# A change to a kernel

A Trainium2 kernel in raw Bass. Each change is traced through the code before it is run; then its result is given, and at the end why.

## The inputs

From the reference program:

~~~python
kernel_name = 'mk_flamingo_gated_d2_seqx_r8_5b5477'
~~~

The reference program's inputs, by name, type and shape:

~~~text
x: float32 [32, 128, 128]
ctx_1024: float32 [32, 128, 128]
mask_Bx1xSxS2_ik1: int32 [32, 1, 128, 128]
g_xattn: float32 [2]
g_ffn: float32 [2]
L0_ffn_Wg: float32 [128, 8]
L0_ffn_W1: float32 [8, 128, 512]
L0_ffn_b1: float32 [8, 512]
L0_ffn_W2: float32 [8, 512, 128]
L0_ffn_b2: float32 [8, 128]
L1_xattn_igate_w: float32 [8, 384]
L1_xattn_igate_b: float32 [8]
L1_xattn_fgate_w: float32 [8, 384]
L1_xattn_fgate_b: float32 [8]
L1_xattn_ln_scale: float32 [128]
L1_ffn_expert_tokens: float32 [8, 128]
L1_ffn_W1: float32 [8, 128, 512]
L1_ffn_b1: float32 [8, 512]
L1_ffn_W2: float32 [8, 512, 512]
L1_ffn_b2: float32 [8, 512]
L1_ffn_W3: float32 [8, 512, 128]
L1_ffn_b3: float32 [8, 128]
~~~

## The kernel

This version passes the check below. Parts that the changes do not touch are left out, as marked.

~~~python
import concourse.bass as bass
from concourse import mybir
from contextlib import ExitStack
F32 = mybir.dt.float32
F32R = mybir.dt.float32r
BF16 = mybir.dt.bfloat16
I32 = mybir.dt.int32
U32 = mybir.dt.uint32
ALU = mybir.AluOpType
ACT = mybir.ActivationFunctionType
AX = mybir.AxisListType
P = 128
B = 32
E = 8
# ... lines 15 to 18 left out
TOPK = 2
NT = TOPK * B + E
# ... lines 21 to 24 left out
CF_ID, CF_UPI, CF_IOTA, CF_P, CF_E, CF_THR, CF_J, CF_U, CF_W = 0, 128, 256, 384, 385, 641, 897, 969, 1041
CB_ID, CB_UPS, CB_ONE, CB_TRI, CB_SEL, CB_T, CB_SELM, CB_W = 0, 128, 256, 384, 512, 544, 608, 616
def constants():
    import numpy as np
    p = np.arange(P)
    cf = np.zeros((P, CF_W), np.float32)
    cf[:, CF_ID:CF_ID + P] = np.eye(P)
    cf[:, CF_UPI:CF_UPI + P] = p[:, None] <= p[None, :]
    cf[:, CF_IOTA:CF_IOTA + P] = p
    cf[:, CF_P] = p
    cf[:, CF_E:CF_E + E * B] = np.repeat(np.arange(E), B)
    cf[:, CF_THR:CF_THR + E * B] = np.tile(np.arange(B) * P, E)
    cf[:, CF_J:CF_J + NT] = np.arange(NT)
    cf[:, CF_U:CF_U + NT] = (np.arange(NT) - (NT - 1)) * P + p[:, None]
    cb = np.zeros((P, CB_W), np.float32)
    cb[:, CB_ID:CB_ID + P] = np.eye(P)
    cb[:, CB_UPS:CB_UPS + P] = p[:, None] < p[None, :]
    cb[:, CB_ONE:CB_ONE + P] = 1
    cb[:, CB_TRI:CB_TRI + P] = np.where(p[:, None] <= p[None, :], 0, -1e30)
    cb[:, CB_SEL:CB_SEL + 32] = (p[:, None] % 32 == np.arange(32)) & (p[:, None] < 96)
    cb[:, CB_T:CB_T + TOPK * B] = np.arange(TOPK * B) + 1
    cb[:, CB_SELM:CB_SELM + 8] = -((p[:, None] % 8 == np.arange(8)) & (p[:, None] % 64 < 24)).astype(np.float32)
    return cf, cb
def wait(eng, sem, value):
    if not isinstance(value, int) or value > 0:
        eng.wait_ge(sem, value)
def wait_apart(eng, sem, value, fence):
    if not isinstance(value, int) or value > 0:
        eng.wait_ge(sem, value)
        fence(eng)
class Chain:
    def __init__(self, eng, sem, i, per):
        self.eng, self.sem, self.base, self.per, self.n = eng, sem, i * (per or 0), per, 0
    def __call__(self, ins, fence=None):
        self.n += 1
        ins.then_inc(self.sem, 1)
        if fence is None:
            self.eng.wait_ge(self.sem, self.base + self.n)
        else:
            wait_apart(self.eng, self.sem, self.base + self.n, fence)
    def step(self, ins, fence=None):
        self.n += 1
        ins.then_inc(self.sem, 1)
        yield
        if fence is None:
            self.eng.wait_ge(self.sem, self.base + self.n)
        else:
            wait_apart(self.eng, self.sem, self.base + self.n, fence)
# ... lines 73 to 77 left out
def skewed(eng, n, stages, unroll=2, slots=2):
    groups = [st if isinstance(st, list) else [st] for st in stages]
    leads = [lead for group in groups for lead, _ in group]
# ... lines 81 to 98 left out
def build(nc, cf_d, cb_d, x_d, ctx_d, mask_d, gx_d, gf_d, wg0_d, w01_d, b01_d, w02_d, b02_d, igw_d,
# ... lines 100 to 103 left out
    y_d = [dram(f"results{l}", ((NT + TOPK * B) * P, P)) for l in range(2)]
    keep = ExitStack()
    def sb(stack, name, shape, dt=F32):
        return stack.enter_context(nc.sbuf_tensor(name, shape, dt))
    def ps(stack, name, shape=(P, 512), dt=F32):
        return stack.enter_context(nc.psum_tensor(name, list(shape), dt))
    def sem(stack, name):
        return stack.enter_context(nc.semaphore(name))
    cf = sb(keep, "cf", [P, CF_W])
    cb = sb(keep, "cb", [P, CB_W], BF16)
# ... lines 114 to 128 left out
    dst = sb(keep, "dst", [P, NT], I32)
    src = sb(keep, "src", [P, NT], I32)
    texp = sb(keep, "texp", [P, NT], I32)
# ... lines 132 to 136 left out
    def gfence(g):
        fences[1] = (fences[1] + 1) % 32
        g.tensor_tensor(junk[1][:, fences[1]:fences[1] + 1], half[:], half[:], ALU.mult)
    ident = cf[:, CF_ID:CF_ID + P]
    identb = cb[:, CB_ID:CB_ID + P]
    identb4 = identb.unsqueeze(1).broadcast_to([P, 4, P])
# ... lines 143 to 145 left out
    s_w, s_small = sem(keep, "weights_in"), sem(keep, "small_in")
    with ExitStack() as st:
# ... lines 148 to 150 left out
        s_c, s_gt, s_b = [sem(st, n) for n in ("const_in", "gates_in", "bias_in")]
        s_bt, s_t = sem(st, "bias_turned"), sem(st, "tanh_done")
        with nc.Block() as block:
            @block.sync
            def _(sp):
                sp.dma_start(cf[:], cf_d).then_inc(s_c, 16)
                sp.dma_start(cbf[:], cb_d).then_inc(s_c, 16)
                for n, bd in enumerate((b01_d, b11_d, b12_d)):
                    sp.dma_start(braw[n * E * FC:(n + 1) * E * FC, :], bd.rearrange("e (c p) -> (e c) p", p=P)).then_inc(s_b, 16)
                for to, row, arrived in ((gts[:, 0:2], gx_d, s_gt), (gts[:, 2:4], gf_d, s_gt), (lnsc[:], lns_d, s_gt),
                                         (gbias[:, 0, :], igb_d, s_small), (gbias[:, 1, :], fgb_d, s_small)):
                    sp.dma_start(to, row.rearrange("(a n) -> a n", a=1).broadcast_to([P, row.shape[0]])).then_inc(arrived, 16)
                sp.dma_start(wr[0][:], wg0_d).then_inc(s_gt, 16)
                for to, bd in zip(bout, (b02_d, b13_d)):
                    sp.dma_start(to[:], bd.rearrange("e d -> (e d)").rearrange("(a n) -> a n", a=1).broadcast_to([P, E * P])).then_inc(s_w, 16)
            @block.scalar
            def _(act):
                with nc.allow_non_contiguous_dma(reason="small weights, transposed on the way in"):
                    act.dma_start(wr[1][:], tok_d.rearrange("e d -> d e")).then_inc(s_small, 16)
                    for r in range(3):
                        act.dma_start(wgate[:, r, 0:NH1], igw_d[:, r * P:(r + 1) * P].rearrange("h d -> d h")).then_inc(s_small, 16)
                        act.dma_start(wgate[:, r, NH1:], fgw_d[:, r * P:(r + 1) * P].rearrange("h d -> d h")).then_inc(s_small, 16)
                act.wait_ge(s_gt, 4 * 16)
                nc.scalar.activation(gts[:], gts[:], ACT.Tanh).then_inc(s_t, 1)
            @block.gpsimd
            def _(g):
                g.memset(half[:], -0.5)
                g.memset(none[:], 0)
            @block.tensor
            def _(pe):
                pe.wait_ge(s_c, 32)
                pe.wait_ge(s_b, 3 * 16)
                nc.tensor.transpose(pb[:, 0:3 * E * FC], braw[:], ident[0:3 * E * FC, 0:3 * E * FC]).then_inc(s_bt, 1)
            @block.vector
            def _(v):
                v.wait_ge(s_c, 32)
                v.tensor_copy(cb[:], cbf[:])
                v.wait_ge(s_bt, 1)
                v.tensor_copy(bT[:], pb[:, 0:3 * E * FC])
                v.wait_ge(s_t, 1)
                v.tensor_scalar(lnsc[:], lnsc[:], gts[:, 1:2], None, ALU.mult)
    def router_pe_dve(st, l):
# ... lines 193 to 199 left out
        for n in ("xn_ready", "xn_t", "xnT_ready", "score_mm", "score_read", "rt_step"):
            o[n] = sem(st, n + str(l))
        o["stored"] = [sem(st, f"xn_stored{l}{k}") for k in range(2)]
# ... lines 203 to 240 left out
    with ExitStack() as st:
# ... lines 242 to 278 left out
        s = {n: sem(st, n + "A") for n in names}
        s_in = [sem(st, f"tile_in{k}") for k in range(2)]
        with nc.Block() as block:
            @block.sync
            def _(sp):
                def load(i, k, h):
                    wait(sp, s["mask_bits"], i - 1)
                    sp.dma_start(xs[:, bass.ds(i, 1), :], x_d[bass.ds(i, 1), :, :].rearrange("a s d -> s a d")).then_inc(s_in[k], 16)
                    sp.dma_start(cx[:, bass.ds(i, 1), :], ctx_d[bass.ds(i, 1), :, :].rearrange("a s d -> s a d")).then_inc(s_in[k], 16)
                    sp.dma_start(mk[:, k, :], mask_d[bass.ds(i, 1), :, :, :].rearrange("a b q k -> (a b q) k")).then_inc(s_in[k], 16)
                    if isinstance(i, int) and i == 4:
                        sp.dma_start(w01, w01_d.rearrange("e d f -> d e f")).then_inc(s_w, 16)
                        for e in range(E):
                            sp.dma_start(w02[:, e], w02_d[e].rearrange("(c p) d -> p c d", p=P)).then_inc(s_w, 16)
                skewed(sp, B, [(5, load), (-4, sp_xn(sp, o, 0))])
                for k in range(2):
                    sp.wait_ge(o["stored"][k], 16 * B // 2)
                sp.wait_ge(s_w, 16 * (3 + E))
                sp.wait_ge(s_small, 16 * 9)
            @block.gpsimd
            def _(g):
# ... lines 300 to 330 left out
            def _(v):
                v.wait_ge(s["init_done"], 1)
                def norm1(i, k, h):
# ... lines 334 to 348 left out
                    yield from ch.step(v.tensor_scalar(anyk[:, k, 1:2], anyk[:, k, 0:1], BIG, None, ALU.mult))
                    ch.end()
                def query(i, k, h):
                    v.wait_ge(s["rstd1"], i + 1)
                    wait(v, s["qk_t"], 2 * i - 2)
                    v.tensor_scalar(mb[:, bass.ds(i, 1), :].rearrange("p a k -> p (a k)"), nz[:, k, :], 1.0, anyk[:, k, 1:2],
                                    ALU.subtract, ALU.mult).then_inc(s["mask_ready"], 1)
                    ch = Chain(v, s["q_step"], i, 5)
                    yield from ch.step(v.tensor_tensor(rs[:, k, :], rs[:, k, :], anyk[:, k, 0:1], ALU.mult))
                    yield from ch.step(v.tensor_scalar(qn[:], xs[:, bass.ds(i, 1), :].rearrange("p a d -> p (a d)"), mv[:, k, 0:1], rs[:, k, :],
                                       ALU.subtract, ALU.mult))
                    q = qn[:].rearrange("p (h d) -> p h d", d=DH0)
                    r = qr[:].rearrange("p (h d) -> p h d", d=DH0)
                    yield from ch.step(v.tensor_copy(qx[:, k, :, 0:24].rearrange("p h (n d) -> p h n d", n=3), q.unsqueeze(2).broadcast_to([P, NH0, 3, DH0])))
                    yield from ch.step(v.tensor_tensor(r, q, qx[:, k, :, 0:8], ALU.subtract))
                    yield from ch.step(v.tensor_copy(qx[:, k, :, 24:40].rearrange("p h (n d) -> p h n d", n=2), r.unsqueeze(2).broadcast_to([P, NH0, 2, DH0])))
# ... lines 365 to 381 left out
                def attended(i, k, h):
# ... lines 383 to 386 left out
                    for a in range(2):
                        last = v.tensor_tensor(at[:].rearrange("p (a t b) d -> p a b t d", a=2, b=2)[:, a],
                                               ov[:, 8 * a:8 * a + 8, 0:DH0].rearrange("p (b t) d -> p b t d", b=2),
                                               rd[:, 8 * a:8 * a + 8].rearrange("p (b t) -> p b t", b=2).unsqueeze(3).broadcast_to([P, 2, 4, DH0]), ALU.mult)
# ... lines 391 to 395 left out
                    yield from ch.step(v.scalar_tensor_tensor(xv, at[:].rearrange("p h d -> p (h d)"), gts[:, 0:1], xv, ALU.mult, ALU.add), vfence)
# ... lines 397 to 400 left out
                def norm2(i, k, h):
# ... lines 402 to 404 left out
                    v.tensor_scalar(o["xn"][:, k, :], xs[:, bass.ds(i, 1), :].rearrange("p a d -> p (a d)"), mvb[:, k, 0:1],
                                    rsb[:, k, :], ALU.subtract, ALU.mult).then_inc(o["xn_ready"], 1)
                skewed(v, B, [[(0, maxima), (2, query), (-6, dve_top(v, o)), (3, norm1), (-3, attended)], (-4, norm2)])
            @block.scalar
            def _(act):
                def operand(n, i, k):
                    act.wait_ge(s["qk_t"], 2 * i + n + 1)
                    wait(act, s["s2_done"], 4 * i - 12)
                    nc.scalar.activation((qT, kT)[n][:, k].rearrange("p a b -> p (a b)"), pqk[:], ACT.Copy).then_inc(s["qk_ready"], 1)
                def max_rows(i, k, h):
                    act.wait_ge(s["m_t"], i + 1)
                    wait(act, s["s2_done"], 4 * i - 4)
                    nc.scalar.activation(mT[:, k % 2, :], pqk[:, 0:P], ACT.Copy).then_inc(s["mT_ready"], 1)
                def exps(i, k, h):
                    for g in range(4):
                        act.wait_ge(s["s2_done"], 4 * i + g + 1)
                        if g == 0:
                            wait(act, s["av_done"], i - 1)
                        nc.scalar.activation(pr[:, k % 2, g, :], p2[g % 2][:], ACT.Exp, scale=float(DH0) ** -0.5).then_inc(s["exp_done"], 1)
                def weighted(i, k, h):
                    act.wait_ge(s["av_done"], i + 1)
                    wait(act, s["out_t"], i - 1)
                    nc.scalar.activation(ao[:, k % 2, :], po[:], ACT.Copy).then_inc(s["ao_ready"], 1)
                skewed(act, B, [(1, lambda i, k, h: operand(0, i, k)), (1, lambda i, k, h: operand(1, i, k)), (-1, exps),
                                (-5, act_xnT(act, o)), (-2, weighted), (0, max_rows)], unroll=4, slots=4)
            @block.tensor
            def _(pe):
                mm = nc.tensor.matmul
                def first(i, k, h):
                    pe.wait_ge(s["qk_ready"], 2 * i + 2)
                    pe.wait_ge(s["mask_ready"], i + 1)
                    for g in range(4):
                        wait(pe, s["max_done"], 4 * i + g - 1)
                        mm(p1[g % 2][:].rearrange("p (t k) -> p t k", t=4), identb,
                           mb[:, bass.ds(i, 1), :].broadcast_to([P, 4, P]), start=True, stop=True)
                        rows = slice(HR * (g % 2), HR * (g % 2) + HR)
# ... lines 441 to 447 left out
                    if n == 0:
                        wait(pe, s["mT_ready"], i - 1)
                    x = (qx, kx)[n]
                    for t in range(8):
                        last = nc.tensor.transpose(pqk[:, t * P:(t + 1) * P], x[:, k % 2, 2 * t:2 * t + 2, :].rearrange("p h d -> p (h d)"), identb)
                    last.then_inc(s["qk_t"], 1)
                def turn_m(i, k, h):
                    pe.wait_ge(s["m_ready"], i + 1)
                    pe.wait_ge(s["qk_ready"], min(2 * i + 4, 2 * B) if isinstance(i, int) else 2 * i + 4)
                    nc.tensor.transpose(pqk[:, 0:P], m3[:].rearrange("p g t -> p (g t)"), identb).then_inc(s["m_t"], 1)
                def second(i, k, h):
                    pe.wait_ge(s["mT_ready"], i + 1)
                    for g in range(4):
                        wait(pe, s["exp_done"], 4 * i + g - 1)
                        mm(p2[g % 2][:].rearrange("p (t k) -> p t k", t=4), mb[:, bass.ds(i, 1), :].rearrange("p a k -> p (a k)"),
                           identb4, start=True, stop=True)
                        rows = slice(HR * (g % 2), HR * (g % 2) + HR)
                        for t in range(4):
                            to = p2[g % 2][:, t * P:(t + 1) * P]
                            j = 4 * (g // 2) + t
                            mm(to, kT[rows, k, j, :], qT[rows, k, j, :], start=False, stop=False, skip_group_check=True)
                            last = mm(to, cb[rows, CB_SELM + j:CB_SELM + j + 1].broadcast_to([HR, P]), mT[rows, k % 2, :],
                                      start=False, stop=True, skip_group_check=True)
                        last.then_inc(s["s2_done"], 1)
                def weigh(i, k, h):
                    pe.wait_ge(s["exp_done"], 4 * i + 4)
                    pe.wait_ge(s["vx_ready"], i + 1)
                    wait(pe, s["ao_ready"], i)
                    for g in range(4):
                        for t in range(4):
                            last = mm(po[32 * t:32 * t + 32, g * P:(g + 1) * P], vx[:, k % 2, head_of(g, t), :],
                                      pr[:, k % 2, g, t * P:(t + 1) * P], start=True, stop=True)
                    last.then_inc(s["av_done"], 1)
                def turn_out(i, k, h):
                    pe.wait_ge(s["ao_ready"], i + 1)
                    wait(pe, s["o_read"], i)
                    for g in range(4):
                        last = nc.tensor.transpose(pv[:, g * P:(g + 1) * P], ao[:, k % 2, g * P:(g + 1) * P], ident)
                    last.then_inc(s["out_t"], 1)
                skewed(pe, B, [(-6, pe_score(pe, o, 0)), (-3, turn_out), (1, lambda i, k, h: turn(0, i, k)), (0, first),
                               (1, lambda i, k, h: turn(1, i, k)), (-1, second), (-5, pe_xnT(pe, o)), (-2, weigh), (0, turn_m)],
                       unroll=4, slots=4)
    if UPTO == "A":
        return keep
    def route(l):
        with ExitStack() as st:
            def t(name, shape, dt=F32):
                return sb(st, f"{name}_r{l}", shape, dt)
            one = t("one", [P, E * B])
            oh = [t("oh0", [P, E, B]), t("oh1", [P, E, B])]
            sel = t("sel", [P, E, B], BF16)
            pre = t("pre", [P, E, B])
            tot = t("tot", [P, E, B])
            run = t("run", [P, E, B])
            exc = t("exc", [P, E, B])
            cmp = t("cmp", [P, E, B])
            cnt, nte, end, off = [t(n, [P, E]) for n in ("cnt", "nte", "end", "off")]
            slf = t("slf", [P, B, 2])
            slot = t("slot", [P, B, 2], I32)
            dsti = t("dsti", [P, NT], I32)
            unused = t("unused", [P, NT])
            hi = t("hi", [P, B, 2], I32)
            lo = t("lo", [P, B, 2], I32)
            hif, lof = t("hif", [P, B, 2]), t("lof", [P, B, 2])
            cmpj = t("cmpj", [P, NT, E])
            tef = t("tef", [P, NT])
            H = B // 2
            ohlo2 = t("ohlo", [P, 2, H, P], BF16)
            ohhi2 = t("ohhi", [P, 2, H, NT], BF16)
            rhs2 = t("rhs", [P, 2, H, 2, NT], BF16)
# ... lines 518 to 525 stand in the diff
                @block.tensor
                def _(pe):
                    pe.wait_ge(s_sel, 1)
                    se = sel[:].rearrange("p e t -> p (e t)")
                    nc.tensor.matmul(pp[:, 0:E * B], cb[:, CB_UPS:CB_UPS + P], se, start=True, stop=True)
                    nc.tensor.matmul(pt[:, 0:E * B], cb[:, CB_ONE:CB_ONE + P], se, start=True, stop=True).then_inc(s_pre, 1)
                    for part in range(TOPK * B // H):
                        pe.wait_ge(s_rhs, part + 1)
                        pe.wait_ge(s_tok, part + 1)
                        for m in range(H):
# ... lines 536 to 541 stand in the diff
                        act.wait_ge(s_wx, 1)
                        nc.scalar.activation(wx[:], wx[:], ACT.Exp).then_inc(s_we, 1)
                    for part in range(TOPK * B // H):
                        act.wait_ge(s_hi, part + 1)
                        nc.scalar.activation(rhs2[:, part % 2, :, 1, :], ohhi2[:, part % 2], ACT.Copy, scale=cf[:, CF_P:CF_P + 1]).then_inc(s_tok, 1)
                @block.vector
                def _(v):
                    ch = Chain(v, s_st, 0, None)
                    tt, ts = v.tensor_tensor, v.tensor_scalar
                    eb = cf[:, CF_E:CF_E + E * B].rearrange("p (e t) -> p e t", e=E)
                    for k in range(2):
                        ch(tt(oh[k][:], topi[:, :, k].unsqueeze(1).broadcast_to([P, E, B]), eb, ALU.is_equal))
                    tt(sel[:], oh[0][:], oh[1][:], ALU.add).then_inc(s_sel, 1)
                    if l == 0:
                        tt(wx[:], topv[:, :, 1], topv[:, :, 0], ALU.subtract).then_inc(s_wx, 1)
                        v.wait_ge(s_we, 1)
                        ch(ts(wt[:, :, 1], wx[:], 1.0, None, ALU.add))
                        ch(v.reciprocal(wt[:, :, 0], wt[:, :, 1]))
                        ch(tt(wt[:, :, 1], wx[:], wt[:, :, 0], ALU.mult))
                        ch(ts(wt[:].rearrange("p t k -> p (t k)"), wt[:].rearrange("p t k -> p (t k)"), gts[:, 2:3], None, ALU.mult))
                    else:
                        ch(v.memset(wt[:], 1.0 / TOPK))
                        ch(ts(wt[:].rearrange("p t k -> p (t k)"), wt[:].rearrange("p t k -> p (t k)"), gts[:, 3:4], None, ALU.mult))
                    ch(v.memset(one[:], 1.0))
                    v.wait_ge(s_pre, 1)
                    ch(v.tensor_copy(pre[:].rearrange("p e t -> p (e t)"), pp[:, 0:E * B]))
                    ch(v.tensor_copy(tot[:].rearrange("p e t -> p (e t)"), pt[:, 0:E * B]))
                    ch(v.tensor_tensor_scan(run[:].rearrange("p e t -> p (e t)"), one[:], tot[:].rearrange("p e t -> p (e t)"),
                                            0.0, ALU.mult, ALU.add))
                    ch(tt(exc[:], run[:], tot[:], ALU.subtract))
                    ch(tt(cnt[:], run[:, :, B - 1], exc[:, :, 0], ALU.subtract))
                    ch(tt(cmp[:], cnt[:].unsqueeze(2).broadcast_to([P, E, B]),
                          cf[:, CF_THR:CF_THR + E * B].rearrange("p (e t) -> p e t", e=E), ALU.is_gt))
                    ch(v.tensor_reduce(nte[:], cmp[:], AX.X, ALU.add))
                    ch(v.tensor_tensor_scan(end[:], one[:, 0:E], nte[:], 0.0, ALU.mult, ALU.add))
                    ch(tt(off[:], end[:], nte[:], ALU.subtract))
                    ch(v.scalar_tensor_tensor(off[:], off[:], float(P), exc[:, :, 0], ALU.mult, ALU.subtract))
                    ch(tt(pre[:], pre[:], exc[:], ALU.add))
                    ch(tt(pre[:], pre[:], off[:].unsqueeze(2).broadcast_to([P, E, B]), ALU.add))
                    for k in range(2):
                        ch(tt(oh[k][:], oh[k][:], pre[:], ALU.mult))
                        ch(v.tensor_reduce(slf[:, :, k], oh[k][:].rearrange("p e t -> p t e"), AX.X, ALU.add))
# ... lines 584 to 609 stand in the diff
                    ch(ts(unused[:], srcf[:], 0.0, None, ALU.is_equal))
                    ch(tt(unused[:], unused[:], cf[:, CF_U:CF_U + NT], ALU.mult))
                    ch(tt(unused[:], unused[:], srcf[:], ALU.add))
                    ch(ts(unused[:], unused[:], float((NT - 1) * P), None, ALU.add))
                    ch(v.tensor_copy(dst[:], unused[:]))
                    ch(ts(srcf[:], srcf[:], float(-P), 0.0, ALU.add, ALU.max))
                    ch(v.tensor_copy(dsti[:], srcf[:]))
                    ch(ts(src[:], dsti[:], 8, 7, ALU.arith_shift_right, ALU.logical_shift_left))
                    ch(ts(dsti[:], dsti[:], P - 1, None, ALU.bitwise_and))
                    ch(tt(src[:], src[:], dsti[:], ALU.bitwise_or))
                    ch.end()
    route(0)
    if UPTO == "R":
        return keep
    def experts(l, hidden, w_out, fn, layer0, loads=()):
        L = len(hidden)
        with ExitStack() as st:
            ix, iy = sb(st, f"ix_f{l}", [P, 2], I32), sb(st, f"iy_f{l}", [P, 2], I32)
            xg = sb(st, f"xg_f{l}", [P, 2, P])
            act_in = [sb(st, f"in{n}_f{l}", [P, 2, (F if n else P)]) for n in range(L + 1)]
            mats = hidden + [(w_out, FC)]
            cols = [F] * L + [P]
            wb = [sb(st, f"w{n}_f{l}", [P, 2, c * cols[n]]) for n, (_, c) in enumerate(mats)]
            bb = [sb(st, f"b{n}_f{l}", [P, 2, FC]) for n in range(L)] + [sb(st, f"b{L}_f{l}", [P, 2, P])]
            y = sb(st, f"y_f{l}", [P, 2, P])
            ptr = ps(st, f"pt_f{l}")
            pmm = [ps(st, f"pm{n}_f{l}") for n in range(L + 1)]
            s_g = [sem(st, f"gathered{k}_f{l}") for k in range(2)]
            s_o = [sem(st, f"stored{k}_f{l}") for k in range(2)]
            s_ix, s_t = sem(st, f"index_ready_f{l}"), sem(st, f"turned_f{l}")
            s_ld = sem(st, f"loaded_f{l}") if loads else None
            s_in = [sem(st, f"input_ready{n}_f{l}") for n in range(L + 1)]
            s_w = [sem(st, f"weights_ready{n}_f{l}") for n in range(L + 1)]
            s_m = [sem(st, f"product{n}_f{l}") for n in range(L + 1)]
            s_y = sem(st, f"result_ready_f{l}")
            with nc.Block() as block:
                @block.gpsimd
                def _(g):
                    def gather(i, k, h):
                        wait(g, s_t, i - 1)
                        g.tensor_tensor(ix[:, k:k + 1], src[:, bass.ds(i, 1)], none[:], ALU.add).then_inc(s_ix, 1)
                        wait_apart(g, s_ix, i + 1, gfence)
                        g.indirect_dma_start(xg[:, k, :], None, xn_d[l], bass.IndirectOffsetOnAxis(ix[:, k:k + 1], axis=0)).then_inc(s_g[k], 16)
                    def scatter(i, k, h):
                        wait_apart(g, s_y, 2 * i + 2, gfence)
                        g.indirect_dma_start(y_d[l], bass.IndirectOffsetOnAxis(iy[:, k:k + 1], axis=0), y[:, k, :], None).then_inc(s_o[k], 16)
                    skewed(g, NT, [(L + 2, gather), (-1, scatter)])
                    for k in range(2):
                        g.wait_ge(s_o[k], 16 * NT // 2)
                @block.tensor
                def _(pe):
                    mm = nc.tensor.matmul
                    def turn(i, k, h):
                        pe.wait_ge(s_g[k], 16 * (h + 1))
                        wait(pe, s_in[0], i)
                        nc.tensor.transpose(ptr[:, 0:P], xg[:, k, :], ident).then_inc(s_t, 1)
                    def layer(n):
                        chunks = hidden[n][1]
                        def stage(i, k, h):
                            pe.wait_ge(s_in[n], i + 1)
                            pe.wait_ge(s_w[n], i + 1)
                            wait(pe, s_in[n + 1], i)
                            for f in range(FC):
                                to = pmm[n][:, f * P:(f + 1) * P]
                                for c in range(chunks):
                                    last = mm(to, wb[n][:, k, c * F + f * P:c * F + (f + 1) * P], act_in[n][:, k, c * P:(c + 1) * P],
                                              start=c == 0, stop=c == chunks - 1)
                            last.then_inc(s_m[n], 1)
                        return stage
# ... lines 679 to 686 left out
                    skewed(pe, NT, [(L + 1, turn)] + [(L - n, layer(n)) for n in range(L)] + [(0, output)], unroll=4)
                @block.scalar
                def _(act):
                    def activate(n):
                        def stage(i, k, h):
                            act.wait_ge(s_m[n], i + 1)
                            wait(act, s_m[n + 1], i - 1)
                            for f in range(FC):
                                last = nc.scalar.activation(act_in[n + 1][:, k, f * P:(f + 1) * P], pmm[n][:, f * P:(f + 1) * P], fn,
                                                            bias=bb[n][:, k, f:f + 1])
                            last.then_inc(s_in[n + 1], 1)
                        return stage
                    skewed(act, NT, [(L - n, activate(n)) for n in range(L)])
                @block.vector
                def _(v):
# ... lines 702 to 724 left out
                    skewed(v, NT, [(L + 1, inputs)] + [(L - n + 1, weights(n)) for n in range(L + 1)] + [(0, result)], unroll=4)
                @block.sync
                def _(sp):
                    for to, frm in loads:
                        sp.dma_start(to, frm).then_inc(s_ld, 16)
                    if loads:
                        sp.wait_ge(s_ld, 16 * len(loads))
# ... lines 732 to 742 left out
    with ExitStack() as st:
        yg = sb(st, "yg_b", [P, 2, TOPK, P])
# ... lines 745 to 750 left out
        s_ctx = sem(st, "ctx_copied_b")
        pT, pG = ps(st, "pT_b"), ps(st, "pG_b")
        names = ("x_added", "norm_step", "var_ready", "rstd_ready", "xn_ready", "turned", "xT_ready", "gates_mm", "gates_read", "w_in")
        s = {n: sem(st, n + "_b") for n in names}
        s_g = [sem(st, f"y_in{k}_b") for k in range(2)]
        with nc.Block() as block:
            @block.sync
            def _(sp):
                sp.dma_start(w11, w11_d.rearrange("e d f -> d e f")).then_inc(s["w_in"], 16)
                for e in range(E):
                    sp.dma_start(w13[:, e], w13_d[e].rearrange("(c p) d -> p c d", p=P)).then_inc(s["w_in"], 16)
                def load(i, k, h):
                    wait(sp, s["x_added"], i - 1)
                    sp.dma_start(yg[:, k], y_d[0][bass.ds(NT * P + i * (TOPK * P), TOPK * P), :].rearrange("(n p) d -> p n d", n=TOPK)).then_inc(s_g[k], 16)
                skewed(sp, B, [(2, load)])
                sp.wait_ge(s["w_in"], 16 * (E + 1))
            @block.gpsimd
            def _(g):
                def root(i, k, h):
                    g.wait_ge(s["var_ready"], i + 1)
                    mo = mvx[:, bass.ds(i, 1), :].rearrange("p a n -> p (a n)")
                    g.tensor_tensor(mo[:, 1:2], mv[:, k, 1:2], half[:], ALU.pow)
                    g.tensor_copy(mo[:, 0:1], mv[:, k, 0:1]).then_inc(s["rstd_ready"], 1)
                skewed(g, B, [(1, root)])
            @block.vector
            def _(v):
                def combine(i, k, h):
# ... lines 778 to 781 left out
                    yield from ch.step(v.scalar_tensor_tensor(tmp[:], yg[:, k, 0, :], wv[:, 0:1], xv, ALU.mult, ALU.add))
                    v.scalar_tensor_tensor(xv, yg[:, k, 1, :], wv[:, 1:2], tmp[:], ALU.mult, ALU.add).then_inc(s["x_added"], 1)
# ... lines 784 to 790 left out
                def normed(i, k, h):
# ... lines 792 to 794 left out
                    v.tensor_scalar(xn[:, k, :], xs[:, bass.ds(i, 1), :].rearrange("p a d -> p (a d)"), mo[:, 0:1], mo[:, 1:2],
                                    ALU.subtract, ALU.mult).then_inc(s["xn_ready"], 1)
# ... lines 797 to 809 left out
            def _(pe):
                def turn(i, k, h):
                    pe.wait_ge(s["xn_ready"], i + 1)
                    pe.wait_ge(s_ctx, i + 1)
                    wait(pe, s["xT_ready"], i)
                    nc.tensor.transpose(pT[:, 0:P], xn[:, k, :], ident)
                    nc.tensor.transpose(pT[:, P:2 * P], cT_in[:, k, :], ident).then_inc(s["turned"], 1)
                def gate(i, k, h):
                    pe.wait_ge(s["xT_ready"], i + 1)
                    wait(pe, s["gates_read"], i)
                    for r in range(3):
                        last = nc.tensor.matmul(pG[:, 0:2 * NH1], xT[:, k, min(r, 1), :], wgate[:, r, :], start=r == 0, stop=r == 2)
                    last.then_inc(s["gates_mm"], 1)
                skewed(pe, B, [(-1, turn), (-2, gate)])
            @block.scalar
            def _(act):
                def context(i, k, h):
                    wait(act, s["turned"], i - 1)
                    nc.scalar.activation(cT_in[:, k, :], cx[:, bass.ds(i, 1), :].rearrange("p a d -> p (a d)"), ACT.Copy).then_inc(s_ctx, 1)
                skewed(act, B, [(0, context)])
    with ExitStack() as st:
        def t(name, shape=(P, B * NH1), dt=F32):
            return sb(st, name + "_g", list(shape), dt)
        ig, fg, ab, l1, mn, lf, cs, a, ac, nac, mm_ = [t(n) for n in ("ig", "fg", "ab", "l1", "mn", "lf", "cs", "a", "ac", "nac", "mm")]
# ... lines 834 to 841 left out
        s = {n: sem(st, n + "_g") for n in names}
        with nc.Block() as block:
            @block.scalar
            def _(act):
                act.wait_ge(s["abs_ready"], 1)
                nc.scalar.activation(l1[:], ab[:], ACT.Exp, scale=-1.0).then_inc(s["exp_done"], 1)
                act.wait_ge(s["exp_done"], 1)
                nc.scalar.activation(l1[:], l1[:], ACT.Ln, bias=1.0).then_inc(s["exp_done"], 1)
                act.wait_ge(s["m_ready"], 1)
                nc.scalar.activation(enm[:].rearrange("p b h -> p (b h)"), mm_[:], ACT.Exp, scale=-1.0).then_inc(s["exp_done"], 1)
            @block.vector
            def _(v):
                ch = Chain(v, s["step"], 0, None)
                tt = v.tensor_tensor
                bh = lambda x: x[:].rearrange("p (b h) -> p b h", b=B)
                bb = lambda n: gbias[:, n, :].unsqueeze(1).broadcast_to([P, B, NH1])
                ch(tt(bh(fg), gall[:, 1], bb(1), ALU.add))
                v.scalar_tensor_tensor(ab[:], fg[:], -1.0, fg[:], ALU.mult, ALU.max).then_inc(s["abs_ready"], 1)
                ch(tt(bh(ig), gall[:, 0], bb(0), ALU.add))
# ... lines 861 to 863 left out
                tt(lf[:], mn[:], l1[:], ALU.subtract).then_inc(s["lf_ready"], 1)
                v.wait_ge(s["pe_done"], 1)
                ch(v.tensor_copy(cs[:], pcs[:, 0:B * NH1]))
                tt(a[:], ig[:], cs[:], ALU.subtract).then_inc(s["a_ready"], 1)
                v.wait_ge(s["pe_done"], 2)
                for n in range(2):
                    v.tensor_tensor_scan(AT[:, n, :], one[:], paT[:, n * P:(n + 1) * P], -3e38, ALU.mult, ALU.max).then_inc(s["AT_ready"], 1)
                v.wait_ge(s["pe_done"], 3)
                ch(v.tensor_copy(ac[:], pAc[:, 0:B * NH1]))
                tt(mm_[:], cs[:], ac[:], ALU.add).then_inc(s["m_ready"], 1)
                ch(v.tensor_scalar(nac[:], ac[:], -1.0, None, ALU.mult))
                for x, to in ((a, parts), (nac, nparts)):
                    g4 = lambda y: y[:].rearrange("p (g c) -> p g c", c=4 * NH1)
                    ch(v.tensor_copy(to[:, :, 0, :], g4(x)))
                    ch(tt(g4(res), g4(x), to[:, :, 0, :], ALU.subtract))
                    ch(v.tensor_copy(to[:, :, 1, :], g4(res)))
                    ch(tt(g4(res), g4(res), to[:, :, 1, :], ALU.subtract))
# ... lines 881 to 886 left out
            def _(pe):
                pe.wait_ge(s["lf_ready"], 1)
                nc.tensor.matmul(pcs[:, 0:B * NH1], cf[:, CF_UPI:CF_UPI + P], lf[:], start=True, stop=True).then_inc(s["pe_done"], 1)
                pe.wait_ge(s["a_ready"], 1)
                nc.tensor.transpose(paT[:, 0:P], a[:, 0:P], ident)
                nc.tensor.transpose(paT[:, P:2 * P], a[:, P:2 * P], ident).then_inc(s["pe_done"], 1)
                pe.wait_ge(s["AT_ready"], 2)
                nc.tensor.transpose(pAc[:, 0:P], AT[:, 0, :], ident)
                nc.tensor.transpose(pAc[:, P:2 * P], AT[:, 1, :], ident).then_inc(s["pe_done"], 1)
                pe.wait_ge(s["parts_ready"], 2)
                for n, x in enumerate((parts, nparts)):
                    for g in range(B // 4):
                        last = nc.tensor.transpose(p3[n][0:96, g * P:(g + 1) * P], x[:, g].rearrange("p t c -> p (t c)"), identb)
                    last.then_inc(s["pe_done"], 1)
# ... lines 901 to 903 left out
    with ExitStack() as st:
# ... lines 905 to 925 left out
        s = {n: sem(st, n + "_c") for n in names}
        with nc.Block() as block:
            @block.sync
            def _(sp):
                skewed(sp, B, [(-4, sp_xn(sp, o, 1))])
                for k in range(2):
                    sp.wait_ge(o["stored"][k], 16 * B // 2)
            @block.gpsimd
            def _(g):
# ... lines 935 to 958 left out
            def _(v):
                v.wait_ge(s["init"], 1)
                def query(i, k, h):
# ... lines 962 to 965 left out
                    spread = lambda x, n: x.unsqueeze(2).broadcast_to([P, NH1, n, DH1])
                    ch = Chain(v, s["q_step"], i, 4)
                    yield from ch.step(v.tensor_scalar(qn[:], xs[:, bass.ds(i, 1), :].rearrange("p a d -> p (a d)"), mo[:, 0:1], mo[:, 1:2],
                                       ALU.subtract, ALU.mult))
# ... lines 970 to 974 left out
                def products(i, k, h):
                    for r in range(2):
# ... lines 977 to 980 left out
                        v.scalar_tensor_tensor(C[:, k, r, :], pq[r][:], float(DH1) ** -0.5, D[:, k, r, :], ALU.mult, ALU.mult).then_inc(s["C_ready"], 1)
                        yield
                def divide(i, k, h):
# ... lines 984 to 988 left out
                    yield from ch.step(v.scalar_tensor_tensor(rt(den[:]), sums, -1.0, rt(enm[:, bass.ds(i, 1), :].rearrange("p a h -> p (a h)")), ALU.mult, ALU.max))
# ... lines 990 to 992 left out
                    v.tensor_tensor(hh[:, k].rearrange("p (t r) d -> p r t d", r=2),
                                    ov[:, :, 0:DH1].rearrange("p (r t) d -> p r t d", r=2),
                                    rt(den[:]).unsqueeze(3).broadcast_to([P, 2, 4, DH1]), ALU.mult).then_inc(s["h_read"], 1)
# ... lines 996 to 1001 left out
                def add(i, k, h):
# ... lines 1003 to 1005 left out
                    yield from ch.step(v.tensor_scalar(hn[:], hh[:, k].rearrange("p h d -> p (h d)"), mv[:, k, 0:1], rs[:, k, :], ALU.subtract, ALU.mult))
                    yield from ch.step(v.tensor_tensor(hn[:], hn[:], lnsc[:], ALU.mult))
# ... lines 1008 to 1012 left out
                def norm2(i, k, h):
# ... lines 1014 to 1016 left out
                    v.tensor_scalar(o["xn"][:, k, :], xs[:, bass.ds(i, 1), :].rearrange("p a d -> p (a d)"), mvb[:, k, 0:1],
                                    rsb[:, k, :], ALU.subtract, ALU.mult).then_inc(o["xn_ready"], 1)
                skewed(v, B, [[(0, products), (-6, dve_top(v, o)), (2, query), (-3, add), (-2, divide)], (-4, norm2)])
            @block.scalar
            def _(act):
# ... lines 1022 to 1042 left out
            def _(pe):
                mm = nc.tensor.matmul
                h4 = lambda x: x.rearrange("p (t k) -> p t k", t=4)
                def exponents(i, k, h):
                    for r in range(2):
# ... lines 1048 to 1050 left out
                        mm(h4(pd[r][:]), identb, cb[:, CB_TRI:CB_TRI + P].unsqueeze(1).broadcast_to([P, 4, P]), start=True, stop=True)
                        mm(h4(pd[r][:]), aT3[:, bass.ds(grp, 1), :].rearrange("p g s -> p (g s)"),
                           cb[0:96, bass.ds(CB_SEL + c0, 4, 2)].unsqueeze(2).broadcast_to([96, 4, P]), start=False, stop=True, skip_group_check=True)
                        for t in range(4):
                            last = mm(pd[r][:, t * P:(t + 1) * P], cb[0:96, bass.ds(CB_SEL + c0 + 2 * t, 1)].broadcast_to([96, P]),
# ... lines 1056 to 1093 left out
    with ExitStack() as st:
        PARTS = 4
        per = B // PARTS
        yg = wts[:, 0:B * TOPK * P].rearrange("p (b n d) -> p b n d", b=B, n=TOPK)
        tmp = sb(st, "tmp_e", [P, 2, P])
        xo = wts[:, B * TOPK * P:B * TOPK * P + B * P].rearrange("p (b d) -> p b d", b=B)
        s_x, s_st = sem(st, "x_added_e"), sem(st, "step_e")
        s_g = [sem(st, f"part_in{c}") for c in range(PARTS)]
        s_o = sem(st, "out_stored")
        with nc.Block() as block:
            @block.sync
            def _(sp):
                for c in range(PARTS):
                    for b in range(c * per, (c + 1) * per, per // 2):
                        at = (NT + b * TOPK) * P
                        sp.dma_start(yg[:, b:b + per // 2].rearrange("p b n d -> p (b n) d"),
                                     y_d[1][at:at + per // 2 * TOPK * P, :].rearrange("(m p) d -> p m d", p=P)).then_inc(s_g[c], 16)
                for c in range(PARTS):
                    sp.wait_ge(s_x, (c + 1) * per)
                    sp.dma_start(out_d[c * per:(c + 1) * per].rearrange("b s d -> s b d"), xo[:, c * per:(c + 1) * per, :]).then_inc(s_o, 16)
                sp.wait_ge(s_o, 16 * PARTS)
            @block.vector
            def _(v):
                for c in range(PARTS):
                    v.wait_ge(s_g[c], 32)
                    def first(i, k, h):
                        i = i + c * per
                        wait(v, s_x, i - 1)
                        xv = xs[:, bass.ds(i, 1), :].rearrange("p a d -> p (a d)")
                        v.scalar_tensor_tensor(tmp[:, k, :], yg[:, bass.ds(i, 1), 0, :].rearrange("p a d -> p (a d)"),
                                               wt[:, bass.ds(i, 1), 0], xv, ALU.mult, ALU.add).then_inc(s_st, 1)
                    def second(i, k, h):
                        i = i + c * per
                        v.wait_ge(s_st, i + 1)
                        v.scalar_tensor_tensor(xo[:, bass.ds(i, 1), :].rearrange("p a d -> p (a d)"),
                                               yg[:, bass.ds(i, 1), 1, :].rearrange("p a d -> p (a d)"),
                                               wt[:, bass.ds(i, 1), 1], tmp[:, k, :], ALU.mult, ALU.add).then_inc(s_x, 1)
                    skewed(v, per, [(1, first), (0, second)])
# ... lines 1132 to 1135 left out
def kernel(**inputs):
# ... lines 1137 to 1141 left out
    cf, cb = constants()
    for name, a in [("const_f32", cf), ("const_small", cb)] + [(n, np.ascontiguousarray(inputs[n])) for n in INS]:
# ... lines 1144 to 1149 left out
~~~

## The check

Each version is built for the chip and then run in the instruction-level simulator with its race detector on. The run must end, and the outputs must be finite and agree with the reference within bounds. A version can fail by a data race, a semaphore race, a deadlock, NaN or inf, wrong values, a read of memory that it has not written, or a refusal by the build. The simulator fills memory that was never written with NaN and refuses most reads of bytes that still belong to an earlier tile.

## Change 1, to the kernel above

~~~diff
--- before.py
+++ after.py
@@ -518,8 +518,8 @@
             srcf = t("srcf", [P, NT])
             wx = t("wx", [P, B])
             pp, pt, pi = [ps(st, f"{n}_r{l}") for n in ("pp", "pt", "pi")]
-            s_st, s_sel, s_pre, s_hi, s_rhs, s_tok, s_inv = [sem(st, f"{n}_r{l}") for n in
-                ("route_step", "sel_ready", "prefix_done", "ohhi_ready", "tile_lists_ready", "token_lists_ready", "inverse_done")]
+            s_st, s_sel, s_pre, s_hf, s_hi, s_rhs, s_tok, s_inv = [sem(st, f"{n}_r{l}") for n in
+                ("route_step", "sel_ready", "prefix_done", "tiles_ready", "ohhi_ready", "tile_lists_ready", "token_lists_ready", "inverse_done")]
             if l == 0:
                 s_wx, s_we = sem(st, "gap_ready"), sem(st, "gap_exp")
             with nc.Block() as block:
@@ -536,6 +536,15 @@
                             last = nc.tensor.matmul(pi[:, 0:2 * NT], ohlo2[:, part % 2, m, :], rhs2[:, part % 2, m].rearrange("p a j -> p (a j)"),
                                                     start=(part == 0 and m == 0), stop=(part == TOPK * B // H - 1 and m == H - 1))
                         last.then_inc(s_inv, 1)
+                @block.gpsimd
+                def _(g):
+                    hf = hif[:].rearrange("p t k -> p (t k)")
+                    g.wait_ge(s_hf, 1)
+                    for part in range(TOPK * B // H):
+                        wait(g, s_rhs, part - 1)
+                        wait(g, s_tok, part - 1)
+                        g.tensor_tensor(ohhi2[:, part % 2], hf[:, part * H:(part + 1) * H].unsqueeze(2).broadcast_to([P, H, NT]),
+                                        cf[:, CF_J:CF_J + NT].unsqueeze(1).broadcast_to([P, H, NT]), ALU.is_equal).then_inc(s_hi, 1)
                 @block.scalar
                 def _(act):
                     if l == 0:
@@ -584,26 +593,23 @@
                     ch(v.tensor_copy(slot[:], slf[:]))
                     ch(ts(hi[:], slot[:], 7, None, ALU.arith_shift_right))
                     ch(ts(lo[:], slot[:], P - 1, None, ALU.bitwise_and))
-                    ch(v.tensor_copy(hif[:], hi[:]))
+                    v.tensor_copy(hif[:], hi[:]).then_inc(s_hf, 1)
                     ch(v.tensor_copy(lof[:], lo[:]))
+                    lf = lof[:].rearrange("p t k -> p (t k)")
+                    for part in range(TOPK * B // H):
+                        ms = slice(part * H, (part + 1) * H)
+                        wait(v, s_inv, part - 1)
+                        ohlo, ohhi, rhs = ohlo2[:, part % 2], ohhi2[:, part % 2], rhs2[:, part % 2]
+                        ch(tt(ohlo, lf[:, ms].unsqueeze(2).broadcast_to([P, H, P]),
+                              cf[:, CF_IOTA:CF_IOTA + P].unsqueeze(1).broadcast_to([P, H, P]), ALU.is_equal))
+                        v.wait_ge(s_hi, part + 1)
+                        tt(rhs[:, :, 0, :], ohhi, cb[:, CB_T + part * H:CB_T + (part + 1) * H].unsqueeze(2).broadcast_to([P, H, NT]),
+                           ALU.mult).then_inc(s_rhs, 1)
                     jb = cf[:, CF_J:CF_J + NT]
                     ch(tt(cmpj[:], end[:].unsqueeze(1).broadcast_to([P, NT, E]), jb.unsqueeze(2).broadcast_to([P, NT, E]), ALU.is_le))
                     ch(v.tensor_reduce(tef[:], cmpj[:], AX.X, ALU.add))
                     ch(ts(tef[:], tef[:], float(E - 1), None, ALU.min))
                     ch(v.tensor_copy(texp[:], tef[:]))
-                    lf = lof[:].rearrange("p t k -> p (t k)")
-                    hf = hif[:].rearrange("p t k -> p (t k)")
-                    for part in range(TOPK * B // H):
-                        ms = slice(part * H, (part + 1) * H)
-                        wait(v, s_inv, part - 1)
-                        ohlo, ohhi, rhs = ohlo2[:, part % 2], ohhi2[:, part % 2], rhs2[:, part % 2]
-                        tt(ohhi, hf[:, ms].unsqueeze(2).broadcast_to([P, H, NT]), jb.unsqueeze(1).broadcast_to([P, H, NT]),
-                           ALU.is_equal).then_inc(s_hi, 1)
-                        ch(tt(ohlo, lf[:, ms].unsqueeze(2).broadcast_to([P, H, P]),
-                              cf[:, CF_IOTA:CF_IOTA + P].unsqueeze(1).broadcast_to([P, H, P]), ALU.is_equal))
-                        v.wait_ge(s_hi, part + 1)
-                        tt(rhs[:, :, 0, :], ohhi, cb[:, CB_T + part * H:CB_T + (part + 1) * H].unsqueeze(2).broadcast_to([P, H, NT]),
-                           ALU.mult).then_inc(s_rhs, 1)
                     v.wait_ge(s_inv, TOPK * B // H)
                     ch(ts(srcf[:], pi[:, 0:NT], float(P), None, ALU.mult))
                     ch(tt(srcf[:], srcf[:], pi[:, NT:2 * NT], ALU.add))
~~~

### Trace

1. The hunks in order:
- Hunk 1 (518) adds the name `s_hf` and the string "tiles_ready". Eight names stand against eight strings, both with "tiles_ready" fourth. Semaphores only.
- Hunk 2 (536) adds a gpsimd queue to the route block. It reads `hif` and `cf`, writes `ohhi2[:, part % 2]`, waits on `s_hf`, `s_rhs`, `s_tok` and increments `s_hi`.
- Hunk 3 (584) changes the `hif` copy from `ch(...)` to `.then_inc(s_hf, 1)`. It moves the part loop ahead of the `cmpj`/`tef`/`texp` lines, and deletes the vector write of `ohhi` that incremented `s_hi`. The vector keeps `wait(v, s_inv, part - 1)`, the `ohlo` write and the `rhs[:, :, 0, :]` write.

2. Sizes: `H = B // 2` = 16, NT = 2*32+8 = 72, and the loops run `TOPK * B // H` = 4 parts. Each of `ohlo2`, `ohhi2` and `rhs2` has two slots: parts 0 and 2 use slot 0, parts 1 and 3 use slot 1. No new tensor is made, so space does not grow.

3. Does gpsimd read `hif` after it is written? The vector runs `v.tensor_copy(hif[:], hi[:]).then_inc(s_hf, 1)`, and gpsimd has `g.wait_ge(s_hf, 1)` before its first part. The source `hi` was written under `ch`, which waited for completion, and the `lo` step was waited as well. Nothing later in the loop rewrites `hif`. The vector's next instruction copies `lo` to `lof`, which are different bytes. The dropped chain step leaves the count consistent, since `Chain.n` advances only on a call and its base is 0. This read is ordered.

4. Is the gpsimd instruction legal? Its output is bf16 `[P, 16, 72]`, with fp32 inputs `hf` and `cf[:, CF_J:CF_J+72]`, both broadcast in the free dimension and all in SBUF. No PSUM operand appears, which is the thing the Trainium skill forbids for GpSimd. The Trainium skill does not list whether `is_equal` is refused there; elementwise `tensor_tensor` does run on that engine. `cf` was filled in an earlier block. No printed line points to a refusal.

5. Is a slot of `ohhi2` overwritten while still read? Its readers are the vector multiply (increments `s_rhs`) and the scalar copy `nc.scalar.activation(rhs2[:, part % 2, :, 1, :], ohhi2[:, part % 2], ...)` (increments `s_tok`).
- Parts 0 and 1: the values -1 and 0 are skipped, and the slots are fresh.
- Part 2: waits for `s_rhs` >= 1 and `s_tok` >= 1, so both readers of part 0 have finished.
- Part 3: waits for 2 and 2, so both readers of part 1 have finished.
The write after read on `ohhi2` holds. The readers wait for `s_hi` >= part + 1, so the read after write holds too. Only gpsimd increments `s_hi`, so a wait cannot be met by another engine's increment.

6. What did the deleted vector write carry with it? Formerly the vector passed `wait(v, s_inv, part - 1)` before issuing the `ohhi` write that raised `s_hi`. Anyone seeing `s_hi` >= part + 1 therefore also knew that the matmuls of part - 2 were complete. The new producer of `s_hi` has no wait on `s_inv`. The question is whether some consumer of `s_hi` relied on that.

7. Vector consumer first. It still executes `wait(v, s_inv, part - 1)` itself before `ohlo` and `rhs[:, :, 0, :]`. At part 2 it waits for `s_inv` >= 1, so both writes come after the tensor engine's part 0 reads of slot 0. At part 3 it waits for 2. These writes remain protected.

8. Scalar consumer, the other half of `rhs2`. Its lines are `act.wait_ge(s_hi, part + 1)`, then the write to `rhs2[:, part % 2, :, 1, :]` incrementing `s_tok`. It has no `s_inv` wait of its own. The tensor engine reads both halves through `rhs2[:, part % 2, m].rearrange("p a j -> p (a j)")` for m = 0..15, after `s_rhs` >= part + 1 and `s_tok` >= part + 1, and raises `s_inv` only on the last of the 16.
- Part 0: `s_hi` = 1, scalar writes slot 0 half 1, `s_tok` = 1; vector writes half 0, `s_rhs` = 1. The tensor engine may now start its 16 matmuls on slot 0.
- Part 2 on gpsimd: the same `s_rhs` >= 1 and `s_tok` >= 1 release it. It writes `ohhi2` slot 0 and raises `s_hi` to 3.
- Part 2 on scalar: once `s_hi` >= 3 and its own part 1 is done, it writes `rhs2` slot 0 half 1.
The same events release the reader of slot 0 and the chain that rewrites it.

9. Could another path supply the missing edge? It would have to run from `s_inv` = 1 to the scalar's part 2 write. Only the vector waits on `s_inv` in the loop; after `s_inv` >= 1 its next increment of a semaphore that others watch is `s_rhs` = 3. Gpsimd's largest wait on `s_rhs` is 2 (part 3), reached by the vector's part 1, where `wait(v, s_inv, 0)` is skipped. Scalar does not wait on `s_rhs`. So no edge exists at part 2. At part 3 the scalar write of slot 1 half 1 likewise lacks an edge after the tensor engine's part 1 reads. The gpsimd instruction covers 16*72 = 1152 elements and may take longer than the matmuls, but duration is not an order between engines, and a race detector looks for the order.

10. The moved lines: `jb` is now defined after the loop and is used only by `cmpj`; gpsimd and the loop do not need it. `end` was complete before the loop, and `texp` is still written before the block ends. The `ohlo` chain step completes before the multiply that raises `s_rhs`, so the tensor engine still sees `ohlo`. The last wait, `s_inv` >= 4, still precedes the reads of `pi`. None of this adds a fault.

11. Weighing: all counts can be reached, since gpsimd's waits look two parts back, so no cycle appears, and every read byte has been written. What remains is the unordered pair of the scalar write of `rhs2[:, 0, :, 1, :]` at part 2 and the tensor engine's part 0 matmul reads, repeated in slot 1 at part 3. The missing edge is structural and holds in `route(0)`, before later stages run. If the late write did land during the matmuls, wrong token indices would follow, but the detector should report the pair first. The forecast is a data race in SBUF.

Verdict before the run: it fails with a data race (chance of passing: 5 in 100).

### Result

The version was refused by the build.

~~~text
AssertionError: tensor_tensor on nc.gpsimd: is_equal with in0 dt.float32, in1 dt.float32 and out dt.bfloat16 has no Pool-engine datapath: with a floating-point out the Pool engine runs only pow, or add, subtract and mult on floating-point inputs (neuron-cc: NCC_IBIR766 "the Pool engine only supports pow/add/subtract/mult for float TensorTensor", or NCC_IXCG966 / NCC_IXCG083 when in0 is a 32- or 64-bit integer); use nc.vector.tensor_tensor
  line 1153, in kernel: build(nc, *args)
  line 627, in build: route(0)
  line 539, in route: @block.gpsimd
  line 546, in _: g.tensor_tensor(ohhi2[:, part % 2], hf[:, part * H:(part + 1) * H].unsqueeze(2).broadcast_to([P, H, NT]),
~~~

## Trying a fix

The build refuses line 546: `g.tensor_tensor(ohhi2...)` uses `ALU.is_equal` with both inputs float32 and a bfloat16 output. For a float output Pool's `tensor_tensor` runs only pow, or add, subtract and mult on floating-point inputs. Change 1 moved this comparison from the vector queue; step 4 found no refusal. A repair must form the one-hot from permitted operations, keeping gpsimd as producer. With tile numbers scaled by 2**30, e = hf - J is 0 or at least 2**30 in size, so (e + 1) - e in fp32 is 1 or 0 exactly. Going back to the vector engine would undo the move. The refusal also hides the race of steps 8 and 9, so scalar must wait for `s_inv`. Other printed Pool `tensor_tensor` calls use pow, mult or integer add.

~~~diff
--- before.py
+++ after.py
@@ -517,4 +517,8 @@
             rhs2 = t("rhs", [P, 2, H, 2, NT], BF16)
             srcf = t("srcf", [P, NT])
+            jbig = t("jbig", [P, NT])
+            apart = t("apart", [P, H, NT])
+            apart1 = t("apart1", [P, H, NT])
+            s_hg = sem(st, f"tile_step_r{l}")
             wx = t("wx", [P, B])
             pp, pt, pi = [ps(st, f"{n}_r{l}") for n in ("pp", "pt", "pi")]
@@ -540,10 +544,14 @@
                 def _(g):
                     hf = hif[:].rearrange("p t k -> p (t k)")
+                    gch = Chain(g, s_hg, 0, None)
                     g.wait_ge(s_hf, 1)
                     for part in range(TOPK * B // H):
                         wait(g, s_rhs, part - 1)
                         wait(g, s_tok, part - 1)
-                        g.tensor_tensor(ohhi2[:, part % 2], hf[:, part * H:(part + 1) * H].unsqueeze(2).broadcast_to([P, H, NT]),
-                                        cf[:, CF_J:CF_J + NT].unsqueeze(1).broadcast_to([P, H, NT]), ALU.is_equal).then_inc(s_hi, 1)
+                        wait(g, s_hi, part)
+                        gch(g.tensor_tensor(apart[:], hf[:, part * H:(part + 1) * H].unsqueeze(2).broadcast_to([P, H, NT]),
+                                            jbig[:].unsqueeze(1).broadcast_to([P, H, NT]), ALU.subtract))
+                        gch(g.tensor_tensor(apart1[:], apart[:], one[:, 0:NT].unsqueeze(1).broadcast_to([P, H, NT]), ALU.add))
+                        g.tensor_tensor(ohhi2[:, part % 2], apart1[:], apart[:], ALU.subtract).then_inc(s_hi, 1)
                 @block.scalar
                 def _(act):
@@ -553,4 +561,5 @@
                     for part in range(TOPK * B // H):
                         act.wait_ge(s_hi, part + 1)
+                        wait(act, s_inv, part - 1)
                         nc.scalar.activation(rhs2[:, part % 2, :, 1, :], ohhi2[:, part % 2], ACT.Copy, scale=cf[:, CF_P:CF_P + 1]).then_inc(s_tok, 1)
                 @block.vector
@@ -594,5 +603,7 @@
                     ch(ts(hi[:], slot[:], 7, None, ALU.arith_shift_right))
                     ch(ts(lo[:], slot[:], P - 1, None, ALU.bitwise_and))
-                    v.tensor_copy(hif[:], hi[:]).then_inc(s_hf, 1)
+                    ch(v.tensor_copy(hif[:], hi[:]))
+                    ch(ts(jbig[:], cf[:, CF_J:CF_J + NT], float(2 ** 30), None, ALU.mult))
+                    ts(hif[:], hif[:], float(2 ** 30), None, ALU.mult).then_inc(s_hf, 1)
                     ch(v.tensor_copy(lof[:], lo[:]))
                     lf = lof[:].rearrange("p t k -> p (t k)")
~~~

Pool now runs only add and subtract on float32 inputs, and the sum is rounded in float32 before the last subtraction, so the one-hot is exact. Each Pool step waits for the previous one. Scalar's part 2 waits for `s_inv` 1, which part 0 can always reach, so no cycle appears. The scratch adds 9,504 bytes per partition and one semaphore; likely both fit. Remaining risk lies in an operand form the build might refuse. Chance of passing: 86 in 100.

The patched version stopped with an error in the simulator.

~~~text
RuntimeError: Attempt to update semaphore #106 out_stored but uncleared and last updated by tanh_done
~~~

### A second try, on top of the first

The first fault is gone: the build accepted the Pool subtractions and additions, and the run reached the last block. The patch fell short in its semaphores. `out_stored` was given number 106, which `tanh_done` had used in the first block and left nonzero, so the update is refused. Change 1 adds `s_hf` and the first try adds `s_hg`, each in `route(0)` and likely again in a second call of `route` for l = 1: four more than before. `out_stored` is the last semaphore the final printed block takes, and the six taken before it raised no such error, so likely only one number too many was taken. The repair must return `s_hg`. The Pool steps can count on `s_hi`, three increments per part, with both consumers waiting for 3 * part + 3. `s_hf` belongs to the change and stays.

~~~diff
--- before.py
+++ after.py
@@ -520,5 +520,4 @@
             apart = t("apart", [P, H, NT])
             apart1 = t("apart1", [P, H, NT])
-            s_hg = sem(st, f"tile_step_r{l}")
             wx = t("wx", [P, B])
             pp, pt, pi = [ps(st, f"{n}_r{l}") for n in ("pp", "pt", "pi")]
@@ -544,14 +543,13 @@
                 def _(g):
                     hf = hif[:].rearrange("p t k -> p (t k)")
-                    gch = Chain(g, s_hg, 0, None)
+                    gch = Chain(g, s_hi, 0, None)
                     g.wait_ge(s_hf, 1)
                     for part in range(TOPK * B // H):
                         wait(g, s_rhs, part - 1)
                         wait(g, s_tok, part - 1)
-                        wait(g, s_hi, part)
                         gch(g.tensor_tensor(apart[:], hf[:, part * H:(part + 1) * H].unsqueeze(2).broadcast_to([P, H, NT]),
                                             jbig[:].unsqueeze(1).broadcast_to([P, H, NT]), ALU.subtract))
                         gch(g.tensor_tensor(apart1[:], apart[:], one[:, 0:NT].unsqueeze(1).broadcast_to([P, H, NT]), ALU.add))
-                        g.tensor_tensor(ohhi2[:, part % 2], apart1[:], apart[:], ALU.subtract).then_inc(s_hi, 1)
+                        gch(g.tensor_tensor(ohhi2[:, part % 2], apart1[:], apart[:], ALU.subtract))
                 @block.scalar
                 def _(act):
@@ -560,5 +558,5 @@
                         nc.scalar.activation(wx[:], wx[:], ACT.Exp).then_inc(s_we, 1)
                     for part in range(TOPK * B // H):
-                        act.wait_ge(s_hi, part + 1)
+                        act.wait_ge(s_hi, 3 * part + 3)
                         wait(act, s_inv, part - 1)
                         nc.scalar.activation(rhs2[:, part % 2, :, 1, :], ohhi2[:, part % 2], ACT.Copy, scale=cf[:, CF_P:CF_P + 1]).then_inc(s_tok, 1)
@@ -614,5 +612,5 @@
                         ch(tt(ohlo, lf[:, ms].unsqueeze(2).broadcast_to([P, H, P]),
                               cf[:, CF_IOTA:CF_IOTA + P].unsqueeze(1).broadcast_to([P, H, P]), ALU.is_equal))
-                        v.wait_ge(s_hi, part + 1)
+                        v.wait_ge(s_hi, 3 * part + 3)
                         tt(rhs[:, :, 0, :], ohhi, cb[:, CB_T + part * H:CB_T + (part + 1) * H].unsqueeze(2).broadcast_to([P, H, NT]),
                            ALU.mult).then_inc(s_rhs, 1)
~~~

The semaphore total falls back to that of change 1, which should free at least the one number that `out_stored` lacked. Pool waits after each of its three steps, so the increments of `s_hi` come in order and 3 * part + 3 is reached exactly when `ohhi2` of that part is written. Both consumers and the last count, 12, agree. The remaining risk is that a further reused number appears, which the single message makes unlikely. Chance of passing: 88 in 100.

The patched version passed the check.

The patch cures the fault for the check: Pool still makes `ohhi2`, by three float operations a part. It was not run on a chip. Scalar's `s_inv` wait was never tested alone. "scalar must wait" is too strong: a gpsimd wait on `s_inv` before it writes `ohhi2` would serve. "must return `s_hg`" is too: one semaphore taken outside `route`, its count carried on from call to call, would likely serve. The semaphore excess was guessed from left-out lines.

## Why change 1 failed

The deciding rule comes from the refusal: what Pool may run in `tensor_tensor` depends on the operation together with the dtypes, and a compare with a floating-point output is outside it. The assertion comes while `route(0)` is built, before any semaphore matters.

Before the change the vector engine issued this compare, after `wait(v, s_inv, part - 1)`. That one wait also covered scalar, which saw `s_hi` only afterwards.

The first try brought a second fault of its own. A semaphore number that is taken again may not be updated while it is uncleared from its earlier use, so an added name can push a later one onto a used number.

On a chip. The build refuses this version, so no program exists and nothing reaches a chip.

The trace in hindsight. Step 4 went wrong. It noted the fp32 inputs, the bf16 output and `is_equal`, then closed with "No printed line points to a refusal". It took "elementwise `tensor_tensor` does run on that engine" to cover every ALU operation. The printed Pool calls gave a hint and no proof: `gfence` uses `ALU.mult`, `root` uses `ALU.pow`, and `gather` uses `ALU.add` on `I32`, and none is a compare.

Step 11 inherits the error: "the detector should report the pair first" supposes a program to simulate. Steps 6 to 9 reason soundly from the printed waits, but no run reached that race without a cure for it: both patched builds already held scalar's wait on `s_inv`. Step 5's counts hold. The patched version passed with `s_hf` kept, so that one added name fits.

To carry over. When a `tensor_tensor` moves from the vector engine to gpsimd, check its ALU operation together with the input and output dtypes against what the Pool engine runs: by this message, with a floating-point output it runs only pow, or add, subtract and mult on floating-point inputs. Settle that before tracing any semaphores, and count the semaphores that the change and its repair add.
